# A change to a kernel

A Trainium2 kernel in raw Bass. Each change is traced through the code before it is run; then its result is given, and at the end why.

## The inputs

The reference program's inputs, by name, type and shape:

~~~text
L0_attn_a_h: float32 [8, 512, 128]
L0_attn_a_Wl: float32 [128, 128]
L0_attn_a_Wr: float32 [128, 128]
L0_attn_a_att_l: float32 [1, 16]
L0_attn_a_att_r: float32 [1, 16]
L0_attn_a_Wf: float32 [128, 128]
L0_attn_a_ln_gamma: float32 [128]
L0_attn_a_ln_beta: float32 [128]
L0_attn_b_Wq: float32 [128, 128]
L0_attn_b_Wk: float32 [128, 128]
L0_attn_b_Wv: float32 [128, 128]
L0_attn_b_Wo: float32 [128, 128]
L0_attn_b_bo: float32 [128]
L0_ffn_router_w: float32 [8, 128]
L0_ffn_w1: float32 [8, 128, 512]
L0_ffn_w2: float32 [8, 512, 128]
~~~

## The kernel

This version passes the check below. Parts that the changes do not touch are left out, as marked.

~~~python
from contextlib import ExitStack, contextmanager
import numpy as np
import concourse.bass as bass
from concourse import mybir
P = 128
D = 128
B, N = 8, 512
TILES = B * N // P
GT = N // P
GROUPS = TILES // GT
HA = 8
HDA = D // HA
HB = 16
HDB = D // HB
E = 8
FF = 512
FC = FF // P
TOPK = 2
SLOTS = B * N * TOPK
SGT = 4
SG = SGT * P
SGROUPS = SLOTS // SG
ST = SLOTS // P
EPS = 1e-5
PARTS = 3
# ... lines 26 to 30 left out
VW = HDB + 1
VC = 32
LANES = 4
# ... lines 34 to 36 left out
I32 = mybir.dt.int32
# ... lines 38 to 42 left out
        self.eng, self.sem, self.base, self.n = eng, sem, 0, 0
    def did(self, ins):
        ins.then_inc(self.sem, 1)
        self.n += 1
    def settle(self):
        self.eng.wait_ge(self.sem, self.base + self.n)
    @contextmanager
    def turn(self, i, per):
        start, self.base = self.n, i * per
        yield
        assert self.n - start == per, (self.n - start, per)
        self.n = start
    def after(self, turns, per):
        self.base, self.n = 0, self.n + turns * per
# ... lines 57 to 59 left out
def tables():
    p, t, k = np.arange(P), np.arange(TILES), np.arange(TOPK)
    f = np.float32
    c = {}
# ... lines 64 to 70 stand in the diff
    c["causal_t"] = (p[:, None] <= p[None, :]).astype(f)
    inv = (f(1.0) / np.power(f(10000.0), np.arange(0, HDB, 2, dtype=f) / f(HDB))).astype(f)
# ... lines 73 to 81 left out
def hybrid_block(nc, a, out):
    with ExitStack() as ctx:
        def sb(name, shape, dt=F32):
            return ctx.enter_context(nc.sbuf_tensor("sb_" + name, shape, dt))
        def sem(name):
            return ctx.enter_context(nc.semaphore(name))
        def sems(name, n):
            return [sem(f"{name}{k}") for k in range(n)]
        def psum(name, cols):
            return ctx.enter_context(nc.psum_tensor(name, [P, cols], F32))
# ... lines 92 to 108 stand in the diff
        x = sb("x", [P, TILES, D])
# ... lines 110 to 117 stand in the diff
        h = sb("h", [P, TILES, D])
        leaky = sb("leaky", [P, 2, N])
# ... lines 120 to 130 left out
        fh = sb("fh", [P, GROUPS, D])
        lg = sb("lg", [P, TILES, E])
# ... lines 133 to 138 left out
        took = sb("took", [P, TILES * E], BF16)
        tot = sb("tot", [P, E, TILES])
        onesf = sb("onesf", [P, E * TILES])
        incl = sb("incl", [P, E, TILES])
        posf = sb("posf", [P, TILES, E])
# ... lines 144 to 151 stand in the diff
        w2b = sb("w2b", [P, 2, FC, D])
        tcol = sb("tcol", [P, 4, SGT], I32)
        ecol = sb("ecol", [P, 4, SGT], I32)
        xg = sb("xg", [P, 4, SGT, D])
        xs = sb("xs", [P, 2, SG])
        hid = sb("hid", [P, FC, SG])
# ... lines 158 to 165 stand in the diff
        nm = sb("nm", [P, 2, QUAD])
        pb = yb[:].rearrange("p u t c -> p (u t c)").rearrange("p (b k j) -> p b k j", b=LANES, j=P)
# ... lines 168 to 182 left out
        const_in = sem("const_in")
        x_in = sems("x_in", 2)
        consts_made = sem("consts_made")
        pool_chain = sem("pool_chain")
# ... lines 187 to 197 stand in the diff
        fr_scaled = sem("fr_scaled")
        fills = sem("fills")
        leaky_ready = sem("leaky_ready")
        sr_done = sem("sr_done")
        attb_ready = sem("attb_ready")
# ... lines 203 to 206 left out
        lg_ready = {r: sem(f"lg_ready{r}") for r in (1, 3)}
# ... lines 208 to 213 stand in the diff
        we_ready = {r: sem(f"we_ready{r}") for r in (1, 3)}
        index_ready = {r: sem(f"index_ready{r}") for r in (1, 3)}
        w_in = {r: sems(f"w_in{r}_", 2) for r in (1, 3)}
        g_in = {r: sems(f"g_in{r}_", 4) for r in (1, 3)}
# ... lines 218 to 225 left out
        yb_in = {r: sems(f"yb_in{r}_", 2) for r in (1, 3)}
        x_done = {r: sem(f"x_done{r}") for r in (1, 3)}
        proj_ready = sem("proj_ready")
        rot_ready = sem("rot_ready")
        qk_ready = sem("qk_ready")
        part1 = sem("part1")
# ... lines 232 to 238 stand in the diff
        bo_added = sem("bo_added")
# ... lines 240 to 242 left out
        qk_in = sems("qk_in", GT)
# ... lines 244 to 260 left out
        out_done = sem("out_done")
# ... lines 262 to 267 stand in the diff
        TAKE_LAG, TURN_RES_LAG, NORM_LAG, OT_LAG, PROJ_LAG, ADD_LAG = 9, 9, 10, 11, 12, 12
# ... lines 269 to 276 left out
        def flat(ap):
            return ap.rearrange("p a d -> p (a d)")
        @block.sync
        def _(sp):
            xt = a["x"].rearrange("(t p) d -> p t d", p=P)
            for half in range(2):
                s = slice(half * TILES // 2, (half + 1) * TILES // 2)
                sp.dma_start(x[:, s, :], xt[:, s, :]).then_inc(x_in[half], 16)
            for k in C:
                sp.dma_start(C[k][:], a["c_" + k]).then_inc(const_in, 16)
# ... lines 287 to 307 stand in the diff
                def load_expert(e, u):
                    sp.dma_start(w1b[:, u], flat(w1r[:, tile(e), :])).then_inc(w_in[r][u], 16)
                    sp.dma_start(w2b[:, u], w2r[:, tile(e)].rearrange("f e c d -> f (e c) d")).then_inc(w_in[r][u], 16)
# ... lines 311 to 319 left out
                for u in range(2):
                    sp.wait_ge(w_in[r][u], 32 * (E // 2 + 1))
                yr = y_dram[n].rearrange("(t p k) d -> p t (k d)", p=P, k=TOPK)
                with sp.Fori(0, GROUPS // 2) as i:
                    for u in range(2):
                        g = i * 2 + u
# ... lines 326 to 341 stand in the diff
                    rows = slice(c * PARTS * HDB, (c + 1) * PARTS * HDB)
                    qsrc = q_dram[:, tile(t)].rearrange("a t d h n -> a (t d) (h n)")
                    ksrc = k_dram[c:c + 1, tile(t)].rearrange("c t d h n -> c (t d) (h n)")
                    sp.dma_start(qb[rows, j], qsrc).then_inc(qk_in[j], 16)
                    sp.dma_start(kb[rows, j + 1], ksrc.broadcast_to([PARTS, HDB, HB * P])).then_inc(qk_in[j], 16)
# ... lines 347 to 355 left out
            with sp.Fori(0, GROUPS) as g:
                sp.wait_ge(x_done[3], g + 3)
                sp.dma_start(ot[:, bass.ds(g * GT, GT), :], x[:, bass.ds(g * GT, GT), :]).then_inc(out_done, 16)
            sp.wait_ge(out_done, 16 * GROUPS)
        @block.gpsimd
        def _(pool):
            ch = Chain(pool, pool_chain)
# ... lines 363 to 400 stand in the diff
                    ch.did(pool.tensor_copy(ecol[:, k], entry_i[:, bass.ds(G * SGT, SGT)]))
# ... lines 402 to 406 left out
                def scatter(k):
                    for j in range(SGT):
                        pool.indirect_dma_start(y_dram[n], bass.IndirectOffsetOnAxis(ap=ecol[:, k, j:j + 1], axis=0),
                                                ys[:, k, j, :], None).then_inc(y_out[r][k], 16)
# ... lines 411 to 417 stand in the diff
                for k in range(2):
                    gather(k)
                def turn(i, last):
                    for k in range(4):
                        G = i * 4 + k
                        if not (last and k >= 2):
                            k2 = (k + 2) % 4
                            hold(xgT_ready[r], G + 3)
                            hold(ys_free[r], G + 3)
                            columns(G + 2, k2)
                            settle_hold()
                            gather(k2)
                        hold(ys_ready[r], G + 1)
                        scatter(k)
# ... lines 432 to 436 left out
                turn(turns - 1, True)
# ... lines 438 to 452 stand in the diff
            pool.wait_ge(v_copied, GROUPS)
# ... lines 454 to 472 left out
        def _(act):
            ch = Chain(act, act_chain)
            def hold(s, value):
                act.wait_ge(s, value)
                act.sem_inc(spacer["act"], 1)
# ... lines 478 to 495 left out
            def ffn(r):
                with act.Fori(0, GROUPS // 2) as i:
                    for u in range(2):
# ... lines 499 to 504 stand in the diff
                        act.activation(hid[:, c], bank[1 + c], ACT.Gelu).then_inc(gelu_done[r], 1)
# ... lines 506 to 512 left out
            for hh in range(HB):
# ... lines 514 to 534 stand in the diff
                    act.wait_ge(nm_ready, g0 * STEPS + s0 + 1)
                    for k in range(QUAD):
                        ins = act.activation(pb[:, s0 % LANES, k, :], ps_s[s0 % 2][:, 2 * k * P:(2 * k + 1) * P], ACT.Exp,
                                             bias=nm[:, s0 % 2, k:k + 1])
                    ins.then_inc(p_ready, 1)
# ... lines 540 to 551 left out
        def _(dve):
            chains = iter(dve_chain)
            def new_chain():
                return Chain(dve, next(chains))
# ... lines 556 to 587 stand in the diff
            dve.tensor_scalar(attpad[:, GROUPS * HA - HA:GROUPS * HA], C["head_of"][:], attr[:, 0:1], None, ALU.mult)\
                .then_inc(consts_made, 1)
# ... lines 590 to 606 stand in the diff
            ch.did(dve.reciprocal(prec[0:HAB, :], psum_row[0:HAB, :]))
            ch.settle()
            dve.tensor_scalar(pa[0:HAB, :], pa[0:HAB, :], prec[0:HAB, 0:1], None, ALU.mult).then_inc(a_dve, 1)
            dve.wait_ge(a_pe, 3)
            ch.did(dve.tensor_tensor(ctxm[:].rearrange("p (b h) -> p b h", h=HA),
                                     bank[7][:, 0:HAB].rearrange("p (b h) -> p b h", h=HA),
                                     C["head_of"][:].unsqueeze(1).broadcast_to([P, GROUPS, HA]), ALU.mult))
# ... lines 614 to 629 stand in the diff
                with ch.turn(i, 16):
                    for u in range(2):
                        g = i * 2 + u
                        for j in range(GT):
# ... lines 634 to 665 stand in the diff
                    ch.did(dve.tensor_reduce(top[:, c], lg[:], AX_X, ALU.max))
# ... lines 667 to 707 left out
                ch.settle()
# ... lines 709 to 726 stand in the diff
                    dve.wait_ge(xgT_ready[r], G + 5)
                    dve.tensor_copy(xs[:, u], bank[0]).then_inc(xs_ready[r], 1)
                def copy_y(G, k):
                    dve.wait_ge(ys_free[r], G + 1)
                    dve.wait_ge(y_ready[r], G + 1)
                    dve.tensor_copy(ys[:, k].rearrange("p a d -> p (a d)"), bank[5 + k % 2]).then_inc(ys_ready[r], 1)
                copy_x(0, 0)
                def turn(i, last):
                    for k in range(4):
                        G = i * 4 + k
                        if not (last and k == 3):
                            copy_x(G + 1, (k + 1) % 2)
                        copy_y(G, k)
# ... lines 740 to 744 left out
                with dve.Fori(0, GROUPS // 2) as i:
                    with ch.turn(i, 8):
                        for u in range(2):
# ... lines 748 to 754 left out
                            for j in range(GT):
                                t = g * GT + j
                                ins = dve.scalar_tensor_tensor(flat(x[:, tile(t), :]), yb[:, u, j, D:2 * D],
                                                               wts[:, 1, tile(t)], upd[:, u, j, :], ALU.mult, ALU.add)
# ... lines 759 to 776 stand in the diff
                sc = ps_s[par][:].rearrange("p (k w j) -> p k w j", w=2, j=P)
# ... lines 778 to 809 left out
        def _(pe):
            ident = C["ident"]
# ... lines 812 to 841 stand in the diff
                                    paT[:, j * HAB + b * HA:j * HAB + (b + 1) * HA], start=(j == 0), stop=(j == GT - 1))
            ins.then_inc(a_pe, 1)
            pe.wait_ge(a_act, 3)
            pe.matmul(bank[7][:, 0:HAB], W["WrT"][:], GT_sb[:], start=True, stop=True).then_inc(a_pe, 1)
            pe.wait_ge(a_dve, 3)
            for b in range(GROUPS):
                ins = pe.matmul(bank[b // GT][:, b % GT * D:(b % GT + 1) * D], ctxT[:, b:b + 1].broadcast_to([P, P]),
                                W["WfT"][:], start=True, stop=True)
                if b % GT == GT - 1:
                    ins.then_inc(a_pe, 1)
            def ffn(r):
# ... lines 853 to 878 stand in the diff
                    for j in range(SGT):
                        ins = pe.transpose(bank[0][:, j * P:(j + 1) * P], xg[:, k, j, :], ident[:])
                    ins.then_inc(xgT_ready[r], 1)
                pe.sem_inc(xgT_ready[r], 4)
                turn_tokens(0, 0)
                def turn(i, last):
                    for k in range(4):
                        G, u = i * 4 + k, k // 2
                        if k % 2 == 0:
                            pe.wait_ge(w_in[r][u], i * 32 + 32)
                        pe.wait_ge(xs_ready[r], G + 1)
                        for c in range(FC):
                            pe.matmul(bank[1 + c], w1b[:, u, c * P:(c + 1) * P], xs[:, k % 2], start=True, stop=True)\
                                .then_inc(h_ready[r], 1)
                        if not (last and k == 3):
                            turn_tokens(i + (k + 1) // 4, (k + 1) % 4)
                        for j in range(SGT):
                            for c in range(FC):
                                if j == 0:
                                    pe.wait_ge(gelu_done[r], G * FC + (c + 1))
                                ins = pe.matmul(bank[5 + k % 2][:, j * D:(j + 1) * D], hid[:, c, j * P:(j + 1) * P],
                                                w2b[:, u, c, :], start=(c == 0), stop=(c == FC - 1))
                        ins.then_inc(y_ready[r], 1)
                with pe.Fori(0, SGROUPS // 4 - 1) as i:
                    turn(i, False)
                turn(SGROUPS // 4 - 1, True)
# ... lines 905 to 921 stand in the diff
                    pe.wait_ge(qk_in[j], g * (16 * 2 * PARTS) + 16 * 2 * PARTS)
                if not isinstance(g, int) or g * STEPS + s >= 2:
                    pe.wait_ge(p_ready, g * STEPS + (s - 1))
                for k in range(QUAD):
                    hc = slice((q * QUAD + k) * P, (q * QUAD + k + 1) * P)
                    ins = pe.matmul(ps_s[s % 2][:, 2 * k * P:(2 * k + 2) * P].rearrange("p (w j) -> p w j", j=P),
# ... lines 928 to 956 left out
            def project(g, j):
                pe.wait_ge(oT_copied, g * GT + j + 1)
                pe.matmul(bank[6 + j % 2][:, P:2 * P], oT[:, j % 2], W["WoT"][:], start=True, stop=True).then_inc(wo_done, 1)
# ... lines 960 to 979 left out
    rows = np.arange(D).reshape(HB, HDB)
    swap = rows.reshape(HB, 2, HDB // 2)[:, ::-1].reshape(HB, HDB).T.reshape(-1)
    rows = rows.T.reshape(-1)
# ... lines 983 to 1002 left out
~~~

## The check

Each version is built for the chip and then run in the instruction-level simulator with its race detector on. The run must end, and the outputs must be finite and agree with the reference within bounds. A version can fail by a data race, a semaphore race, a deadlock, NaN or inf, wrong values, a read of memory that it has not written, or a refusal by the build. The simulator fills memory that was never written with NaN and refuses most reads of bytes that still belong to an earlier tile.

## Change 1, to the kernel above

~~~diff
--- before.py
+++ after.py
@@ -64,7 +64,8 @@
     c["ident"] = np.eye(P, dtype=f)
     c["before"] = (p[:, None] < p[None, :]).astype(f)
     c["iota"] = np.tile(np.arange(P, dtype=f), (P, 1))
-    c["entry"] = (TOPK * (P * t[None, None, :] + p[:, None, None]) + k[None, :, None]).astype(f).reshape(P, -1)
+    c["entry_p"] = (TOPK * p[:, None] + k[None, :]).astype(f)
+    c["entry_t"] = np.tile(t.astype(f), (P, 1))
     c["order"] = np.tile((E - np.arange(E)).astype(f), (P, 1))
     c["head_of"] = (p[:, None] // HDA == np.arange(HA)[None, :]).astype(f)
     c["causal"] = (p[None, :] <= p[:, None]).astype(np.int32)
@@ -92,17 +93,16 @@
         ps_s = [psum("ps_s0", 1024), psum("ps_s1", 1024)]
         bank = [ps_s[0][:, 0:512], ps_s[0][:, 512:1024], ps_s[1][:, 0:512], ps_s[1][:, 512:1024]]
         bank += [psum(f"bank{k}", 512)[:, :] for k in range(4, 8)]
-        c_shapes = {"ident": P, "before": P, "iota": P, "entry": TOPK * TILES, "order": E, "head_of": HA,
+        c_shapes = {"ident": P, "before": P, "iota": P, "entry_p": TOPK, "entry_t": TILES, "order": E, "head_of": HA,
                     "causal_t": P, "cosq": N, "sinq": N, "cosk": N, "sink": N}
         C = {k: sb("c_" + k, [P, w]) for k, w in c_shapes.items()}
         causal = sb("causal", [P, P], I32)
         W = {k: sb(k, [P, D]) for k in ("WrT", "WfT", "WqT", "WqrT", "WkT", "WkrT", "WvT", "WoT")}
-        rwT = sb("rwT", [P, E])
+        rwT = sb("rwT", [P, P])
         attr = sb("attr", [P, 1])
         gamma = sb("gamma", [P, D])
         beta = sb("beta", [P, D])
         bo = sb("bo", [P, D])
-        neghalf = sb("neghalf", [P, TILES])
         zeros = sb("zeros", [P, 512])
         ones_bf = sb("ones_bf", [P, P], BF16)
         before_bf = sb("before_bf", [P, P], BF16)
@@ -110,8 +110,10 @@
         mean = sb("mean", [P, TILES])
         vareps = sb("vareps", [P, TILES])
         rstd = sb("rstd", [P, TILES])
-        stat6 = sb("stat6", [P, GT, 6])
-        mv = sb("mv", [P, GT, 2])
+        root = sb("root", [P, TILES])
+        seed = sb("seed", [P, TILES], I32)
+        stat6 = sb("stat6", [P, 2 * GT, 6])
+        mv = sb("mv", [P, 2 * GT, 2])
         xn = sb("xn", [P, 2, GT, D])
         xnT = sb("xnT", [P, 2, GT * P])
         upd = sb("upd", [P, 2, GT, D])
@@ -144,8 +146,10 @@
         pos = sb("pos", [P, TOPK, TILES])
         pos_i = sb("pos_i", [P, 2, TOPK * TILES], I32)
         pos_hl = sb("pos_hl", [P, 2, TOPK * TILES])
-        hot_lo = sb("hot_lo", [P, 2, TOPK, P])
-        hot_hi = sb("hot_hi", [P, 2, TOPK, ST])
+        hot_lo = sb("hot_lo", [P, 2, TOPK, GT, P], BF16)
+        hot_hi = sb("hot_hi", [P, 2, TOPK, GT, ST], BF16)
+        hot_en = sb("hot_en", [P, 2, TOPK, GT, 2, ST], BF16)
+        entry_pt = sb("entry_pt", [P, 2 * ST])
         entry_i = sb("entry_i", [P, ST], I32)
         token_i = sb("token_i", [P, ST], I32)
         w1b = sb("w1b", [P, 2, FF])
@@ -158,8 +162,9 @@
         ys = sb("ys", [P, 4, SGT, D])
         yb = sb("yb", [P, 2, GT, TOPK * D])
         rot = hid[:].rearrange("p (m c) n -> p m c n", m=2)
-        qk = sb("qk", [P, 2, N])
-        part = sb("part", [P, 2, PARTS, N], BF16)
+        qk = yb[:].rearrange("p u t c -> p u (t c)").rearrange("p u (m n) -> p u m n", n=N)
+        part = [v[:].rearrange("p a b c -> p (a b c)").bitcast(BF16)[:, 0:2 * PARTS * N]
+                .rearrange("p (m c n) -> p m c n", m=2, c=PARTS) for v in (xg, ys)]
         vE = sb("vE", [P, TILES + 1, HB * VW])
         qb = h[:].rearrange("p t d -> p (t d)").bitcast(BF16).rearrange("p (j c) -> p j c", j=GT)
         kb = sb("kb", [P, GT + 1, HB * P], BF16)
@@ -187,11 +192,9 @@
         act_chain = sem("act_chain")
         dve_chain = [sem(f"dve_chain{k}") for k in range(12)]
         spacer = {e: sem("spacer_" + e) for e in ("pool", "act", "dve")}
-        stats_done = sems("stats_done", 5)
-        rstd_ready = sems("rstd_ready", 5)
         xn_ready = sems("xn_ready", 4)
-        xn_saved = sems("xn_saved", 4)
-        xn_out = {r: sem(f"xn_out{r}") for r in (1, 3)}
+        h_kept = sem("h_kept")
+        xn_out = {r: sems(f"xn_out{r}_", 2) for r in (1, 3)}
         xT_ready = sems("xT_ready", 4)
         xnT_ready = sems("xnT_ready", 4)
         fr_ready = sem("fr_ready")
@@ -208,6 +211,9 @@
         lg_read = {r: sem(f"lg_read{r}") for r in (1, 3)}
         took_ready = {r: sem(f"took_ready{r}") for r in (1, 3)}
         rank_ready = {r: sem(f"rank_ready{r}") for r in (1, 3)}
+        hi_ready = {r: sem(f"hi_ready{r}") for r in (1, 3)}
+        en_ready = {r: sem(f"en_ready{r}") for r in (1, 3)}
+        ent_ready = {r: sem(f"ent_ready{r}") for r in (1, 3)}
         hot_ready = {r: sem(f"hot_ready{r}") for r in (1, 3)}
         hot_used = {r: sem(f"hot_used{r}") for r in (1, 3)}
         wd_ready = {r: sem(f"wd_ready{r}") for r in (1, 3)}
@@ -232,7 +238,7 @@
         rest1 = sem("rest1")
         part2 = sem("part2")
         part3 = sem("part3")
-        parts_out = sem("parts_out")
+        parts_out = sems("parts_out", 2)
         parts_free = sem("parts_free")
         v_ready = sem("v_ready")
         v_copied = sem("v_copied")
@@ -262,6 +268,18 @@
         xnT_read = {0: fr_ready, 1: lg_ready[1], 2: v_ready, 3: lg_ready[3]}
         block = ctx.enter_context(nc.Block())
         NCONST = len(C) + 1 + len(W) + 5
+        def by_group(eng, body, tail):
+            for g in range(2):
+                body(g, g)
+            with eng.Fori(1, GROUPS // 2) as i:
+                for u in range(2):
+                    body(i * 2 + u, u)
+            for g in range(GROUPS, GROUPS + tail):
+                body(g, g % 2)
+        def have(g, lag):
+            return not isinstance(g, int) or 0 <= g - lag < GROUPS
+        def later(g):
+            return not isinstance(g, int) or g >= 2
         def tile(t):
             return bass.ds(t, 1)
         TURN_LAG, WEIGH_LAG = 2, 5
@@ -287,21 +305,18 @@
             sp.dma_start(causal[:], a["c_causal"]).then_inc(const_in, 16)
             for k in W:
                 sp.dma_start(W[k][:], a[k]).then_inc(const_in, 16)
-            sp.dma_start(rwT[:], a["rwT"]).then_inc(const_in, 16)
+            sp.dma_start(rwT[:, 0:E], a["rwT"]).then_inc(const_in, 16)
             sp.dma_start(attr[:], a["attr"]).then_inc(const_in, 16)
             for dst, k in ((gamma, "gamma"), (beta, "beta"), (bo, "bo")):
                 sp.dma_start(dst[:], a[k].broadcast_to([P, D])).then_inc(const_in, 16)
             def ffn(r):
                 n = r // 2
-                sp.sem_inc(xn_saved[r], 2)
                 rows = xn_dram[n].rearrange("(t p) d -> p t d", p=P)
                 with sp.Fori(0, GROUPS // 2) as i:
                     for u in range(2):
                         g = i * 2 + u
                         sp.wait_ge(xn_ready[r], g + 1)
-                        sp.dma_start(rows[:, bass.ds(g * GT, GT), :], xn[:, u]).then_inc(xn_out[r], 16)
-                        sp.wait_ge(xn_out[r], g * 16 + 16)
-                        sp.sem_inc(xn_saved[r], 1)
+                        sp.dma_start(rows[:, bass.ds(g * GT, GT), :], xn[:, u]).then_inc(xn_out[r][u], 16)
                 sp.sem_inc(ys_free[r], 4)
                 w1r = a["w1"].rearrange("e d f -> d e f")
                 w2r = a["w2"].rearrange("e (c f) d -> f e c d", f=P)
@@ -326,16 +341,28 @@
                         sp.wait_ge(x_done[r], g + 1)
                         sp.dma_start(yb[:, u], yr[:, bass.ds(g * GT, GT), :]).then_inc(yb_in[r][u], 16)
             ffn(1)
-            sp.sem_inc(parts_free, 1)
+            sp.sem_inc(parts_free, 2)
             src = (q_dram, k_dram)
-            with sp.Fori(0, GROUPS) as g:
-                sp.wait_ge(part3, g * 2 + 4)
+            GROUP_OUT = 16 * 2 * PARTS
+            def store_parts(i, u):
+                sp.wait_ge(part3, i * 4 + (2 * u + 6))
                 for m in range(2):
                     for c in range(PARTS):
-                        dst = src[m][c].rearrange("t d h n -> (d h) t n")[:, bass.ds(g * GT, GT), :]
-                        sp.dma_start(dst, part[:, m, c, :].rearrange("p (t n) -> p t n", n=P)).then_inc(parts_out, 16)
-                sp.wait_ge(parts_out, g * (16 * 2 * PARTS) + 16 * 2 * PARTS)
+                        dst = src[m][c].rearrange("t d h n -> (d h) t n")[:, bass.ds((i * 2 + u) * GT, GT), :]
+                        sp.dma_start(dst, part[u][:, m, c, :].rearrange("p (t n) -> p t n", n=P))\
+                            .then_inc(parts_out[u], 16)
+            def stored(i, u):
+                sp.wait_ge(parts_out[u], i * GROUP_OUT + GROUP_OUT)
                 sp.sem_inc(parts_free, 1)
+            store_parts(0, 0)
+            with sp.Fori(0, GROUPS // 2 - 1) as i:
+                store_parts(i, 1)
+                stored(i, 0)
+                store_parts(i + 1, 0)
+                stored(i, 1)
+            store_parts(GROUPS // 2 - 1, 1)
+            for u in range(2):
+                stored(GROUPS // 2 - 1, u)
             def load_qk(g, j):
                 t = g * GT + j
                 for c in range(PARTS):
@@ -363,38 +390,41 @@
             def hold(s, value):
                 pool.wait_ge(s, value)
                 pool.sem_inc(spacer["pool"], 1)
-            pool.memset(neghalf[:], -0.5).then_inc(consts_made, 1)
+            pool.memset(rwT[:, E:P], 0.0).then_inc(consts_made, 1)
             pool.memset(zeros[:], 0.0).then_inc(consts_made, 1)
             pool.memset(ones_bf[:], 1.0).then_inc(consts_made, 1)
             pool.memset(onesf[:], 1.0).then_inc(consts_made, 1)
             pool.memset(attpad[:], 0.0).then_inc(consts_made, 1)
-            def make_rstd(r):
-                pool.wait_ge(stats_done[r], GROUPS)
-                pool.tensor_tensor(rstd[:], vareps[:], neghalf[:], ALU.pow).then_inc(rstd_ready[r], 1)
             pool.wait_ge(consts_made, 7)
             pool.wait_ge(const_in, 16 * NCONST)
-            make_rstd(0)
-            pool.sem_inc(xn_saved[0], 2)
             with pool.Fori(0, GROUPS // 2) as i:
                 for u in range(2):
                     g = i * 2 + u
+                    hold(xn_ready[0], g + 1)
+                    pool.tensor_copy(h[:, bass.ds(g * GT, GT), :], xn[:, u]).then_inc(h_kept, 1)
                     hold(sr_done, g + 1)
                     pool.tensor_copy(attb[:, u], attpad[:, bass.ds(GROUPS * HA - HA - g * HA, GROUPS * HA)])\
                         .then_inc(attb_ready, 1)
-                    hold(xn_ready[0], g + 1)
-                    pool.tensor_copy(h[:, bass.ds(g * GT, GT), :], xn[:, u]).then_inc(xn_saved[0], 1)
             pool.tensor_tensor(x[:], x[:], beta[:].unsqueeze(1).broadcast_to([P, TILES, D]), ALU.add)\
                 .then_inc(beta_added, 1)
-            make_rstd(4)
             def ffn(r):
                 n = r // 2
-                make_rstd(r)
                 if r == 1:
+                    pool.wait_ge(xn_ready[1], 1)
                     pool.memset(vE[:], 1.0).then_inc(fills, 1)
                     pool.memset(qb, 1.0).then_inc(fills, 1)
                     pool.memset(kb[:], 0.0).then_inc(fills, 1)
                     pool.memset(vp[:], 0.0).then_inc(fills, 1)
                     pool.memset(vd[:], 0.0).then_inc(fills, 1)
+                with pool.Fori(0, GROUPS // 2) as i:
+                    for u in range(2):
+                        g = i * 2 + u
+                        hold(hot_used[r], g + 1)
+                        hold(hi_ready[r], g + 1)
+                        pool.tensor_tensor(
+                            hot_en[:, u, :, :, 1, :], hot_hi[:, u],
+                            C["entry_t"][:, bass.ds(g * GT, GT)].unsqueeze(1).unsqueeze(3)
+                            .broadcast_to([P, TOPK, GT, ST]), ALU.mult).then_inc(ent_ready[r], 1)
                 pool.wait_ge(index_ready[r], 1)
                 def columns(G, k):
                     ch.did(pool.tensor_copy(tcol[:, k], token_i[:, bass.ds(G * SGT, SGT)]))
@@ -411,7 +441,8 @@
                 def settle_hold():
                     ch.settle()
                     pool.sem_inc(spacer["pool"], 1)
-                pool.wait_ge(xn_saved[r], GROUPS + 2)
+                for u in range(2):
+                    pool.wait_ge(xn_out[r][u], 16 * (GROUPS // 2))
                 for k in range(2):
                     columns(k, k)
                 ch.settle()
@@ -438,15 +469,18 @@
                 for k in range(4):
                     pool.wait_ge(y_out[r][k], 16 * SGT * turns)
             ffn(1)
-            make_rstd(2)
-            pool.sem_inc(part3, 2)
-            with pool.Fori(0, GROUPS) as g:
-                for m in range(2):
-                    pool.wait_ge(part1, g * 2 + m + 1)
-                    pool.tensor_tensor(qk[:, m], qk[:, m], part[:, m, 0], ALU.subtract).then_inc(rest1, 1)
-                for m in range(2):
-                    pool.wait_ge(part2, g * 2 + m + 1)
-                    pool.tensor_tensor(part[:, m, 2], qk[:, m], part[:, m, 1], ALU.subtract).then_inc(part3, 1)
+            pool.sem_inc(part3, 4)
+            def rests(g, u):
+                if have(g, 0):
+                    for m in range(2):
+                        pool.wait_ge(part1, g * 2 + m + 1)
+                        pool.tensor_tensor(qk[:, u, m], qk[:, u, m], part[u][:, m, 0], ALU.subtract).then_inc(rest1, 1)
+                if have(g, 1):
+                    for m in range(2):
+                        pool.wait_ge(part2, g * 2 + m - 1)
+                        pool.tensor_tensor(part[1 - u][:, m, 2], qk[:, 1 - u, m], part[1 - u][:, m, 1], ALU.subtract)\
+                            .then_inc(part3, 1)
+            by_group(pool, rests, 1)
             pool.wait_ge(xn_ready[2], GROUPS)
             pool.tensor_tensor(x[:], x[:], bo[:].unsqueeze(1).broadcast_to([P, TILES, D]), ALU.add)\
                 .then_inc(bo_added, 1)
@@ -499,6 +533,15 @@
                         copy_xT(r, i * 2 + u, u)
                 act.wait_ge(wd_ready[r], 1)
                 act.activation(wts[:, 1], wts[:, 1], ACT.Exp).then_inc(we_ready[r], 1)
+                with act.Fori(0, GROUPS // 2) as i:
+                    for u in range(2):
+                        g = i * 2 + u
+                        act.wait_ge(hot_used[r], g + 1)
+                        act.wait_ge(hi_ready[r], g + 1)
+                        for c in range(TOPK):
+                            ins = act.activation(hot_en[:, u, c, :, 0, :], hot_hi[:, u, c], ACT.Copy,
+                                                 scale=C["entry_p"][:, c:c + 1])
+                        ins.then_inc(en_ready[r], 1)
                 with act.Fori(0, SGROUPS) as G:
                     for c in range(FC):
                         act.wait_ge(h_ready[r], G * FC + (c + 1))
@@ -514,21 +557,24 @@
                 act.dma_start(kb[KROWS:KR1, 0, hh * P:(hh + 1) * P], pT[0:1, 0, :].bitcast(BF16)[:, 0:P]).then_inc(mark_in, 16)
             act.wait_ge(mark_in, 16 * (HB + 1))
             act.sem_inc(mark_ready, 1)
-            with act.Fori(0, GROUPS // 2) as i:
-                for u in range(2):
-                    g = i * 2 + u
+            def project(g, u):
+                if have(g, 0):
                     copy_xT(2, g, u)
-                    hold(v_ready, g + 3)
+                if have(g, 1):
+                    hold(v_ready, g + 2)
                     act.activation(
-                        vE[:, bass.ds(g * GT + 1, GT), :].rearrange("p t (h c) -> p (t h) c", c=VW)[:, :, 0:HDB],
-                        bank[6 + u].rearrange("p (th c) -> p th c", c=HDB), ACT.Copy).then_inc(v_copied, 1)
+                        vE[:, bass.ds((g - 1) * GT + 1, GT), :].rearrange("p t (h c) -> p (t h) c", c=VW)[:, :, 0:HDB],
+                        bank[6 + (1 - u)].rearrange("p (th c) -> p th c", c=HDB), ACT.Copy).then_inc(v_copied, 1)
+                if have(g, 2):
                     for m in range(2):
-                        act.wait_ge(parts_free, g + 1)
-                        act.wait_ge(qk_ready, g * 2 + m + 1)
-                        act.activation(part[:, m, 0], qk[:, m], ACT.Copy).then_inc(part1, 1)
+                        act.wait_ge(rest1, g * 2 + m - 3)
+                        act.activation(part[u][:, m, 1], qk[:, u, m], ACT.Copy).then_inc(part2, 1)
+                if have(g, 1):
                     for m in range(2):
-                        act.wait_ge(rest1, g * 2 + m + 1)
-                        act.activation(part[:, m, 1], qk[:, m], ACT.Copy).then_inc(part2, 1)
+                        act.wait_ge(parts_free, g)
+                        act.wait_ge(qk_ready, g * 2 + m - 1)
+                        act.activation(part[1 - u][:, m, 0], qk[:, 1 - u, m], ACT.Copy).then_inc(part1, 1)
+            by_group(act, project, 2)
             def slot(g, s):
                 g0, s0, there = step_at(g, s, 0)
                 if there:
@@ -556,32 +602,49 @@
             def hold(s, value):
                 dve.wait_ge(s, value)
                 dve.sem_inc(spacer["dve"], 1)
-            def stats(ch, src, g, done):
-                for j in range(GT):
-                    ch.did(dve.bn_stats(stat6[:, j, :], flat(src[:, tile(g * GT + j), :])))
+            def stats(ch, src, i):
+                for j in range(2 * GT):
+                    ch.did(dve.bn_stats(stat6[:, j, :], flat(src[:, tile(i * 2 * GT + j), :])))
                 ch.settle()
                 dve.sem_inc(spacer["dve"], 1)
-                for j in range(GT):
+                for j in range(2 * GT):
                     ch.did(dve.bn_aggr(mv[:, j, :], stat6[:, j, :]))
                 ch.settle()
-                dve.sem_inc(spacer["dve"], 1)
-                ch.did(dve.tensor_copy(mean[:, bass.ds(g * GT, GT)], mv[:, :, 0]))
-                dve.tensor_scalar(vareps[:, bass.ds(g * GT, GT)], mv[:, :, 1], EPS, None, ALU.add).then_inc(done, 1)
-            def norm(r, extra):
-                dve.wait_ge(rstd_ready[r], 1)
-                with dve.Fori(0, GROUPS // 2) as i:
-                    for u in range(2):
-                        g = i * 2 + u
-                        dve.wait_ge(xT_ready[r], g + 1)
-                        if r != 2:
-                            dve.wait_ge(xn_saved[r], g + 1)
+                cols = bass.ds(i * 2 * GT, 2 * GT)
+                ch.did(dve.tensor_scalar(mean[:, cols], mv[:, :, 0], 1.0, None, ALU.mult))
+                ch.did(dve.tensor_scalar(vareps[:, cols], mv[:, :, 1], EPS, None, ALU.add))
+            def make_rstd(ch):
+                ch.settle()
+                ch.did(dve.tensor_scalar(seed[:], vareps[:].bitcast(I32), 1, None, ALU.logical_shift_right))
+                ch.settle()
+                ch.did(dve.tensor_scalar(rstd[:].bitcast(I32), seed[:], -1.0, float(0x5F3759DF), ALU.mult, ALU.add))
+                ch.settle()
+                for _ in range(4):
+                    ch.did(dve.tensor_tensor(root[:], rstd[:], rstd[:], ALU.mult))
+                    ch.settle()
+                    ch.did(dve.scalar_tensor_tensor(root[:], root[:], -0.5, vareps[:], ALU.mult, ALU.mult))
+                    ch.settle()
+                    ch.did(dve.scalar_tensor_tensor(rstd[:], root[:], 1.5, rstd[:], ALU.add, ALU.mult))
+                    ch.settle()
+            def norm(r, post, lag):
+                def body(g, u):
+                    if have(g, 0):
+                        if later(g):
+                            dve.wait_ge(xT_ready[r], g + 1)
+                            if r == 0:
+                                dve.wait_ge(h_kept, g - 1)
+                            if r in (1, 3):
+                                dve.wait_ge(xn_out[r][u], out_count(g, u))
                         for j in range(GT):
                             t = g * GT + j
                             ins = dve.tensor_scalar(xn[:, u, j, :], flat(x[:, tile(t), :]), mean[:, tile(t)],
                                                     rstd[:, tile(t)], ALU.subtract, ALU.mult)
                         ins.then_inc(xn_ready[r], 1)
-                        if extra:
-                            extra(i, g, u)
+                    if have(g, lag):
+                        post(g - lag, (u - lag) % 2)
+                def out_count(g, u):
+                    return g * 8 - 8 * u
+                by_group(dve, body, lag)
             dve.wait_ge(consts_made, 5)
             dve.wait_ge(const_in, 16 * NCONST)
             dve.tensor_copy(before_bf[:], C["before"][:]).then_inc(consts_made, 1)
@@ -590,17 +653,18 @@
             ch = new_chain()
             for half in range(2):
                 dve.wait_ge(x_in[half], 16)
-                with dve.Fori(half * GROUPS // 2, (half + 1) * GROUPS // 2) as g:
-                    with ch.turn(g, 9):
-                        stats(ch, x, g, stats_done[0])
-            ch.after(GROUPS, 9)
-            def leaky_part(i, g, u):
-                dve.wait_ge(sr_done, g + 1)
-                dve.wait_ge(fr_ready, g + 3)
+                with dve.Fori(half * GROUPS // 4, (half + 1) * GROUPS // 4) as i:
+                    with ch.turn(i, 18):
+                        stats(ch, x, i)
+            ch.after(GROUPS // 2, 18)
+            make_rstd(ch)
+            def leaky_part(G, u):
+                dve.wait_ge(sr_done, G + 1)
+                dve.wait_ge(fr_ready, G + 3)
                 dve.tensor_scalar(leaky[:, u], bank[2 + u], 0.01, None, ALU.mult).then_inc(fr_scaled, 1)
-                dve.wait_ge(fr_scaled, g + 1)
+                dve.wait_ge(fr_scaled, G + 1)
                 dve.tensor_tensor(leaky[:, u], leaky[:, u], bank[2 + u], ALU.max).then_inc(leaky_ready, 1)
-            norm(0, leaky_part)
+            norm(0, leaky_part, 1)
             dve.wait_ge(sr_done, GROUPS + 2)
             dve.tensor_reduce(nmax[0:HAB, :], bank[4][0:HAB, :], AX_X, ALU.max, negate=True).then_inc(a_dve, 1)
             dve.wait_ge(a_act, 1)
@@ -614,16 +678,19 @@
             ch.settle()
             dve.tensor_reduce(ctxT[:], ctxm[:].rearrange("p (b h) -> p b h", h=HA), AX_X, ALU.add).then_inc(a_dve, 1)
             dve.wait_ge(a_act, 5)
-            dve.wait_ge(xn_saved[0], GROUPS + 2)
+            dve.wait_ge(h_kept, GROUPS)
             ch = new_chain()
-            with dve.Fori(0, GROUPS) as g:
-                with ch.turn(g, 10):
-                    hg = h[:, bass.ds(g * GT, GT), :]
-                    ch.did(dve.tensor_tensor(hg, hg, fh[:, tile(g), :].broadcast_to([P, GT, D]), ALU.add))
+            with dve.Fori(0, GROUPS // 2) as i:
+                with ch.turn(i, 20):
+                    for u in range(2):
+                        g = i * 2 + u
+                        hg = h[:, bass.ds(g * GT, GT), :]
+                        ch.did(dve.tensor_tensor(hg, hg, fh[:, tile(g), :].broadcast_to([P, GT, D]), ALU.add))
                     ch.settle()
                     dve.sem_inc(spacer["dve"], 1)
-                    stats(ch, h, g, stats_done[4])
-            dve.wait_ge(rstd_ready[4], 1)
+                    stats(ch, h, i)
+            ch.after(GROUPS // 2, 20)
+            make_rstd(ch)
             dve.wait_ge(beta_added, 1)
             ch = new_chain()
             with dve.Fori(0, GROUPS // 2) as i:
@@ -634,32 +701,34 @@
                             t = g * GT + j
                             ch.did(dve.scalar_tensor_tensor(upd[:, u, j, :], flat(h[:, tile(t), :]), mean[:, tile(t)],
                                                             gamma[:], ALU.subtract, ALU.mult))
-                        ch.settle()
+                    ch.settle()
+                    for u in range(2):
+                        g = i * 2 + u
                         for j in range(GT):
                             t = g * GT + j
                             ch.did(dve.scalar_tensor_tensor(flat(x[:, tile(t), :]), upd[:, u, j, :], rstd[:, tile(t)],
                                                             flat(x[:, tile(t), :]), ALU.mult, ALU.add))
+                    ch.settle()
             ch.after(GROUPS // 2, 16)
-            ch.settle()
-            def all_stats(r):
+            def all_stats():
                 ch = new_chain()
-                with dve.Fori(0, GROUPS) as g:
-                    with ch.turn(g, 9):
-                        stats(ch, x, g, stats_done[r])
-                ch.after(GROUPS, 9)
-                ch.settle()
+                with dve.Fori(0, GROUPS // 2) as i:
+                    with ch.turn(i, 18):
+                        stats(ch, x, i)
+                ch.after(GROUPS // 2, 18)
+                make_rstd(ch)
             def bc(ap, n):
                 return ap.unsqueeze(2).broadcast_to([P, TILES, n])
             def order():
                 return C["order"][:].unsqueeze(1).broadcast_to([P, TILES, E])
             def ffn(r):
-                all_stats(r)
-                def keep_logits(i, g, u):
-                    dve.wait_ge(lg_ready[r], g + 3)
-                    dve.tensor_scalar(lg[:, bass.ds(g * GT, GT), :],
-                                      bank[2 + u][:, 0:GT * E].rearrange("p (t e) -> p t e", e=E), 1.0, None, ALU.mult)\
+                all_stats()
+                def keep_logits(G, u):
+                    dve.wait_ge(lg_ready[r], G + 3)
+                    dve.tensor_scalar(lg[:, bass.ds(G * GT, GT), :],
+                                      bank[2 + u].rearrange("p (t e) -> p t e", t=GT)[:, :, 0:E], 1.0, None, ALU.mult)\
                         .then_inc(lg_read[r], 1)
-                norm(r, keep_logits)
+                norm(r, keep_logits, 2)
                 ch = new_chain()
                 dve.wait_ge(lg_read[r], GROUPS + 2)
                 for c in range(TOPK):
@@ -709,18 +778,23 @@
                 ch.did(dve.reciprocal(wts[:, 0], den[:]))
                 ch.settle()
                 ch.did(dve.tensor_tensor(wts[:, 1], wts[:, 1], wts[:, 0], ALU.mult))
-                with dve.Fori(0, TILES // 2) as i:
+                with dve.Fori(0, GROUPS // 2) as i:
                     for u in range(2):
-                        t = i * 2 + u
-                        dve.wait_ge(hot_used[r], t + 1)
-                        for c in range(TOPK):
-                            col = bass.ds(c * TILES + t, 1)
-                            dve.tensor_scalar(hot_lo[:, u, c], C["iota"][:], pos_hl[:, 1, col], None, ALU.is_equal)
-                            ins = dve.tensor_scalar(hot_hi[:, u, c], C["iota"][:, 0:ST], pos_hl[:, 0, col],
-                                                    C["entry"][:, col], ALU.is_equal, ALU.mult)
-                        ins.then_inc(hot_ready[r], 1)
-                dve.wait_ge(hot_used[r], TILES + 2)
-                ch.did(dve.tensor_copy(entry_i[:], bank[6][:, 0:ST]))
+                        g = i * 2 + u
+                        at = bass.ds(g * GT, GT)
+                        def place(part, n):
+                            v = pos_hl[:, part].rearrange("p (k t) -> p k t", k=TOPK)[:, :, at]
+                            return v.unsqueeze(3).broadcast_to([P, TOPK, GT, n])
+                        def count(n):
+                            return C["iota"][:, 0:n].unsqueeze(1).unsqueeze(1).broadcast_to([P, TOPK, GT, n])
+                        dve.wait_ge(hot_used[r], g + 1)
+                        dve.tensor_tensor(hot_hi[:, u], count(ST), place(0, ST), ALU.is_equal).then_inc(hi_ready[r], 1)
+                        dve.tensor_tensor(hot_lo[:, u], count(P), place(1, P), ALU.is_equal).then_inc(hot_ready[r], 1)
+                dve.wait_ge(hot_used[r], GROUPS + 2)
+                ch.did(dve.tensor_copy(entry_pt[:], bank[6][:, 0:2 * ST]))
+                ch.settle()
+                ch.did(dve.scalar_tensor_tensor(entry_i[:], entry_pt[:, ST:2 * ST], float(TOPK * P), entry_pt[:, 0:ST],
+                                                ALU.mult, ALU.add))
                 ch.settle()
                 dve.tensor_scalar(token_i[:], entry_i[:], 1, None, ALU.logical_shift_right).then_inc(index_ready[r], 1)
                 def copy_x(G, u):
@@ -759,18 +833,18 @@
                             ins.then_inc(x_done[r], 1)
                 dve.wait_ge(x_done[r], GROUPS + 2)
             ffn(1)
-            all_stats(2)
-            def rotate(i, g, u):
+            all_stats()
+            def rotate(G, u):
                 for m, (cos, sin) in enumerate((("cosq", "sinq"), ("cosk", "sink"))):
                     for c, tab in enumerate((cos, sin)):
-                        dve.wait_ge(proj_ready, g * 4 + 2 * m + c + 1)
+                        dve.wait_ge(proj_ready, G * 4 + 2 * m + c + 1)
                         dve.tensor_tensor(rot[:, m, c], bank[2 + 2 * m + c], C[tab][:], ALU.mult).then_inc(rot_ready, 1)
+                dve.wait_ge(part3, G * 2 + 2)
                 for m in range(2):
-                    dve.wait_ge(rot_ready, g * 4 + 2 * m + 6)
-                    dve.wait_ge(part3, g * 2 + m + 1)
-                    dve.tensor_tensor(qk[:, m], rot[:, m, 0], rot[:, m, 1], ALU.add).then_inc(qk_ready, 1)
+                    dve.wait_ge(rot_ready, G * 4 + 2 * m + 6)
+                    dve.tensor_tensor(qk[:, u, m], rot[:, m, 0], rot[:, m, 1], ALU.add).then_inc(qk_ready, 1)
             dve.sem_inc(rot_ready, 4)
-            norm(2, rotate)
+            norm(2, rotate, 1)
             def softmax(g, s):
                 par = s % 2
                 hold(s_ready, g * STEPS + s + 1)
@@ -812,30 +886,34 @@
             pe.wait_ge(const_in, 16 * NCONST)
             pe.wait_ge(consts_made, 7)
             def transposed(r, g, u):
+                if later(g):
+                    pe.wait_ge(xnT_ready[r], g - 1)
                 pe.wait_ge(xn_ready[r], g + 1)
                 for j in range(GT):
                     ins = pe.transpose(bank[u][:, j * P:(j + 1) * P], xn[:, u, j, :], ident[:])
                 ins.then_inc(xT_ready[r], 1)
-                pe.wait_ge(xnT_ready[r], g + 1)
             pe.sem_inc(xT_ready[0], 2)
             pe.sem_inc(fr_ready, 2)
             pe.matmul(bank[4][0:HAB, :], zeros[:, 0:HAB], zeros[:, :], start=True, stop=True)
             pe.sem_inc(sr_done, 2)
-            with pe.Fori(0, GROUPS // 2) as i:
-                for u in range(2):
-                    g = i * 2 + u
+            def additive(g, u):
+                if have(g, 0):
                     transposed(0, g, u)
-                    pe.matmul(bank[2 + u], W["WrT"][:], xnT[:, u], start=True, stop=True).then_inc(fr_ready, 1)
-                    pe.wait_ge(attb_ready, g + 1)
-                    pe.wait_ge(leaky_ready, g + 1)
+                if have(g, 1):
+                    pe.wait_ge(xnT_ready[0], g)
+                    pe.matmul(bank[2 + (1 - u)], W["WrT"][:], xnT[:, 1 - u], start=True, stop=True).then_inc(fr_ready, 1)
+                if have(g, 2):
+                    pe.wait_ge(attb_ready, g - 1)
+                    pe.wait_ge(leaky_ready, g - 1)
                     pe.matmul(bank[4][0:HAB, :], attb[:, u], leaky[:, u], start=False, stop=True,
                               skip_group_check=True).then_inc(sr_done, 1)
+            by_group(pe, additive, 2)
             pe.wait_ge(a_dve, 2)
             for j in range(GT):
                 ins = pe.transpose(bank[5][:, j * HAB:(j + 1) * HAB], pa[0:HAB, j * P:(j + 1) * P], ident[0:HAB, 0:HAB])
             ins.then_inc(a_pe, 1)
             pe.wait_ge(a_act, 2)
-            pe.wait_ge(xn_saved[0], GROUPS + 2)
+            pe.wait_ge(h_kept, GROUPS)
             for b in range(GROUPS):
                 for j in range(GT):
                     ins = pe.matmul(bank[6][:, b * HA:(b + 1) * HA], h[:, b * GT + j, :],
@@ -853,26 +931,32 @@
                 pe.sem_inc(xT_ready[r], 2)
                 pe.sem_inc(lg_ready[r], 2)
                 pe.sem_inc(lg_read[r], 2)
+                def logits(g, u):
+                    if have(g, 0):
+                        transposed(r, g, u)
+                    if have(g, 1):
+                        pe.wait_ge(xnT_ready[r], g)
+                        pe.wait_ge(lg_read[r], g)
+                        for j in range(GT):
+                            ins = pe.matmul(bank[2 + (1 - u)][:, j * P:(j + 1) * P], xnT[:, 1 - u, j * P:(j + 1) * P],
+                                            rwT[:], start=True, stop=True)
+                        ins.then_inc(lg_ready[r], 1)
+                by_group(pe, logits, 1)
+                pe.wait_ge(took_ready[r], 1)
+                pe.matmul(bank[4][:, 0:TILES * E], before_bf[:], took[:], start=True, stop=True)
+                pe.matmul(bank[5][:, 0:TILES * E], ones_bf[:], took[:], start=True, stop=True).then_inc(rank_ready[r], 1)
+                pe.matmul(bank[6][:, 0:2 * ST], zeros[:, 0:P], zeros[:, 0:2 * ST], start=True, stop=True)
+                pe.sem_inc(hot_used[r], 2)
                 with pe.Fori(0, GROUPS // 2) as i:
                     for u in range(2):
                         g = i * 2 + u
-                        transposed(r, g, u)
-                        pe.wait_ge(lg_read[r], g + 1)
-                        for j in range(GT):
-                            ins = pe.matmul(bank[2 + u][:, j * E:(j + 1) * E], xnT[:, u, j * P:(j + 1) * P], rwT[:],
-                                            start=True, stop=True)
-                        ins.then_inc(lg_ready[r], 1)
-                pe.wait_ge(took_ready[r], 1)
-                pe.matmul(bank[4][:, 0:TILES * E], before_bf[:], took[:], start=True, stop=True)
-                pe.matmul(bank[5][:, 0:TILES * E], ones_bf[:], took[:], start=True, stop=True).then_inc(rank_ready[r], 1)
-                pe.matmul(bank[6][:, 0:ST], zeros[:, 0:P], zeros[:, 0:ST], start=True, stop=True)
-                pe.sem_inc(hot_used[r], 2)
-                with pe.Fori(0, TILES // 2) as i:
-                    for u in range(2):
-                        pe.wait_ge(hot_ready[r], i * 2 + u + 1)
+                        for s in (hot_ready[r], en_ready[r], ent_ready[r]):
+                            pe.wait_ge(s, g + 1)
                         for c in range(TOPK):
-                            ins = pe.matmul(bank[6][:, 0:ST], hot_lo[:, u, c], hot_hi[:, u, c], start=False, stop=True,
-                                            skip_group_check=True)
+                            for j in range(GT):
+                                ins = pe.matmul(bank[6][:, 0:2 * ST], hot_lo[:, u, c, j],
+                                                hot_en[:, u, c, j].rearrange("p a b -> p (a b)"),
+                                                start=False, stop=True, skip_group_check=True)
                         ins.then_inc(hot_used[r], 1)
                 def turn_tokens(i, k):
                     pe.wait_ge(g_in[r][k], i * (16 * SGT) + 16 * SGT)
@@ -905,17 +989,22 @@
             ffn(1)
             pe.sem_inc(xT_ready[2], 2)
             pe.sem_inc(v_ready, 2)
-            with pe.Fori(0, GROUPS // 2) as i:
-                for u in range(2):
-                    g = i * 2 + u
+            def projections(g, u):
+                if have(g, 0):
                     transposed(2, g, u)
+                if have(g, 1):
+                    G, v = g - 1, 1 - u
+                    pe.wait_ge(xnT_ready[2], g)
                     for m, k in enumerate(("WqT", "WqrT", "WkT", "WkrT")):
-                        pe.wait_ge(rot_ready, g * 4 + m + 1)
-                        pe.matmul(bank[2 + m], W[k][:], xnT[:, u], start=True, stop=True).then_inc(proj_ready, 1)
+                        pe.wait_ge(rot_ready, G * 4 + m + 1)
+                        pe.matmul(bank[2 + m], W[k][:], xnT[:, v], start=True, stop=True).then_inc(proj_ready, 1)
+                    if not isinstance(G, int) or G >= 2:
+                        pe.wait_ge(v_copied, G - 1)
                     for j in range(GT):
-                        ins = pe.matmul(bank[6 + u][:, j * D:(j + 1) * D], xnT[:, u, j * P:(j + 1) * P], W["WvT"][:],
+                        ins = pe.matmul(bank[6 + v][:, j * D:(j + 1) * D], xnT[:, v, j * P:(j + 1) * P], W["WvT"][:],
                                         start=True, stop=True)
                     ins.then_inc(v_ready, 1)
+            by_group(pe, projections, 1)
             def scores(g, s):
                 j, q = divmod(s, NQUAD)
                 if q == 0:
~~~

### Trace

**Step 1. Inventory, in diff order.**
- `tables`: `entry` becomes `entry_p` [P,2] and `entry_t` [P,32].
- SBUF: `rwT` widens to [P,P], `neghalf` goes, and `root` and `seed` are new. `stat6` and `mv` double. `hot_lo` and `hot_hi` become bf16 by group, with `hot_en` and `entry_pt` new. `qk` now lies over `yb`, and `part` over `xg` and `ys`.
- Semaphores: `stats_done`, `rstd_ready` and `xn_saved` go. `h_kept`, `hi_ready`, `en_ready` and `ent_ready` arrive, and `xn_out` and `parts_out` split by slot.
- Helpers: `by_group`, `have`, `later`.
- SP: xn stores without an inner wait; part stores double-buffered.
- Pool: pow removed, h copy moved, `ent` product added, `rests` skewed.
- ACT: `en` product, skewed `project`.
- DVE: two-group stats, Newton rstd, lagged `norm`, grouped one-hots, `rotate` by slot.
- PE: skewed `additive`, `logits`, `projections`; grouped index matmuls.

**Step 2. Space and aliases.** Removed: 4096 (qk) + 6144 (part) + 3072 (old hots) + 384 = 13696 bytes. Added: 4096 + 2048 + 4096 (hots) + 512 + 136 + 480 + 256 + 128 = 11752. The total shrinks. `yb` holds 1024 floats per u, exactly m=2 by n=512. `xg` holds 2048 floats, or 4096 bf16, and 3072 are used.

**Step 3. Loop helper.** GROUPS is 8. `by_group` gives g=0, 1, then `i*2+u` for i=1..3 (2..7), then 8 and, for tail 2, 9. `have` is always true in the loop, where g≥2 covers lag 2. At g=8 `have(8,0)` is false and `have(8,1)` true. `(u - lag) % 2` gives G's parity each time.

**Step 4. Constants.** Does the `rwT` memset collide with its DMA? Columns 8..127 and 0..7 are disjoint. PE waits for both `const_in` and `consts_made` 7. Pool still makes five increments and DVE two. NCONST follows `len(C)`.

**Step 5. Stats and rstd.** One turn is 8 `bn_stats` + 8 `bn_aggr` + 2 = 18. Halves run i=0..1 and 2..3, eight tiles a turn, which matches `x_in`. The h loop is 2+18=20. The update loop is 8+8=16. `after` then gives 72, 80, 64.
In `make_rstd`, y0 is the bits' shift subtracted from the magic constant. The arithmetic is fp32, as the Trainium skill's vector engine page states, so the seed loses about 64 units, harmless before four Newton steps. The step is root=y², root·(−0.5)·v, (root+1.5)·y: correct. Every dependent pair has a `settle`, and the last precedes `norm`.

**Step 6. xn slots.** For g≥2 DVE waits `xT_ready` g+1; with 2 preset that is transposes through g−2. r=0 adds `h_kept` g−1, the same groups. For r=1, g=2 waits 8·2=16, g=3 waits 24−8=16, g=7 waits 48: three stores of slot 1. Only one store per slot is in flight.
Are g=0,1 safe unwaited? Before r=1, `h_kept` GROUPS and `sr_done` GROUPS+2 were awaited. Before r=2, pool awaited `xn_out` 64 on both slots before gathering, and DVE consumed the results. Before r=3, DVE saw every `proj_ready`, after the transposes. This closes.

**Step 7. Additive pipeline.** PE step g does transpose g, fr g−1, sr g−2. fr for g−1 overwrites the bank read by leaky g−3; PE's step g−1 already waited `leaky_ready` ≥ g−2, covering it. DVE leaky(G) needs fr(G) at PE step G+1, which needs norm(G+1), issued before leaky(G). Pool at g copies h first, then waits for `sr_done` g+1, through g−2, done in PE step g. No cycle. Pool's beta addition follows `xn_ready[0]` = 8, so the reads of x are over. The later fill of `qb` (over h) waits `xn_ready[1]` ≥ 1, after DVE's settled update.

**Step 8. Router.** PE logits(G) waits `lg_read` = G+1, freeing G−2. DVE lag 2 reads G in step G+2; PE needs only G−2 from DVE step G. The bank view [P,4,128] sliced to 8 columns matches output at `j*P`.

**Step 9. Index matmul.** For g=0 `hot_used` is 2, at least 1. DVE writes hi and lo; ACT writes half 0, Pool half 1 of `hot_en`; PE waits all three at g+1. At g=2, `hot_used` 3 requires PE's group 0, which required both readers of `hot_hi[0]`. Final wait 10 = 2+8.
Are values exact in bf16? `entry_p` ≤ 255, `entry_t` ≤ 31: yes. The sum 256t+2p+k equals the old entry. Bank 6 is cleared over columns 0..127 by the `start=True` zero matmul, so bits stay set. Operands have at most three free dims (k,t,n), which `s3s3d3_tt` admits. Pool touches SBUF only. ACT's scale is a [P,1] fp32 operand, a form the Trainium skill's ScalarE page gives. DVE's wait before a dynamically sliced `tensor_tensor` carries no spacer. Neither did the former `tensor_scalar` with a dynamic column; whether the builder distinguishes the two is not shown.

**Step 10. Projections.** PE waits `rot_ready` 4G+m+1, which with 4 preset means G−1's read of that bank. `v_copied` G−1 frees bank 6+v of G−2. ACT waits `v_ready` g+2 for g−1: right with 2 preset.
DVE writes `qk[u]` after `part3` ≥ 2G+2, with 4 preset, groups through G−2. ACT part1(g−1) waits `parts_free` g, stored through g−3, and `qk_ready` 2g+m−1. Part2(g−2) waits `rest1` 2g+m−3. Pool's part3(g−1) waits `part2` 2g+m−1. All match.
Cycle check at g=4: ACT part1(3) needs qk(3), needing part3 through 1, made at Pool step 2 from part2(1) at ACT step 3. It precedes.

**Step 11. Stores.** `store_parts(i,u)` waits 4i+2u+6 = 4+2(2i+u)+2. Group 2i+2 needs the store of 2i, signalled by `stored(i,0)` before `store_parts(i+1,0)`. `stored(3,u)` waits 384 = 4·96 on each slot before any `load_qk`, so DRAM is ordered as well.

**Step 12. Alias lifetimes.** First part writes follow `parts_free`, raised by SP after `ffn(1)`, and `qk_ready`, raised by DVE after its yb reads. Pool has awaited all `y_out` scatters. In `ffn(3)` Pool gathers into `xg` only after `index_ready[3]`, behind attention and so behind the stores. This closes.

**Step 13. Weighing.** No fault was found. The riskiest access is `part` over `ys` and `xg`, closed by `pe`-side consumption plus `sp.sem_inc(parts_free, 2)` after `ffn(1)`. The remaining doubt is builder limits and unseen lines. A pass is forecast.

Verdict before the run: it passes the check (chance of passing: 80 in 100).

### Result

The version deadlocked.

~~~text
DeadlockException: Deadlock detected!
simulate(): machine quiescent with 14 timeline(s) still parked — deadlock:
  Core 0: ACT waits for SP, SP waits for PL, PL waits for ACT.
  The program has branches, so an instruction said to be still to come may never run.
  Core 0: ACT is stuck at I-1778 (RegisterAlu, just before kernel.py:576): parts_free (Sem221) is 2 and must be >= 3. SP I-241 (EventSemaphore, just before kernel.py:352) would add 1, but comes 10 instructions after I-6883, where SP is stuck; 3 more instructions would add to it.
  Core 0: SP is stuck at I-6883 (FusedRegOps, just before kernel.py:352): part3 (Sem218) is 6 and must be >= 8. PL I-1022 (TensorTensor, kernel.py:481) would add 1, but comes 4 instructions after I-1014, where PL is stuck; 5 more instructions would add to it.
  Core 0: PL is stuck at I-1014 (TensorTensor, kernel.py:477): part1 (Sem215) is 4 and must be >= 5. ACT I-1744 (Activation, kernel.py:576) adds 1 on each pass of its loop, and ACT is stuck in 
~~~

## Trying a fix

The message gives a ring of three. ACT waits for `parts_free` 3 before the first copy of group 2; SP, at 2, adds it only in `stored(0, 0)`, which stands behind `store_parts(0, 1)`. There SP waits for `part3` 8, the preset 4 plus groups 0 and 1; it is 6. Pool adds group 1's in `rests` at g=2, but first waits for `part1` 5, the first copy of group 2. That is the one ACT holds back; the last entry is cut. ACT itself runs `part2` of group g-2 before `part1` of g-1, so group 1's second part is already ordered ahead. The change's Pool order, `have(g, 0)` before `have(g, 1)`, sets it off. A repair can finish group g-1 before it waits for group g. Waiting for each store earlier in SP would also do, but would give up its overlapping stores.

~~~diff
--- before.py
+++ after.py
@@ -472,8 +472,4 @@
             pool.sem_inc(part3, 4)
             def rests(g, u):
-                if have(g, 0):
-                    for m in range(2):
-                        pool.wait_ge(part1, g * 2 + m + 1)
-                        pool.tensor_tensor(qk[:, u, m], qk[:, u, m], part[u][:, m, 0], ALU.subtract).then_inc(rest1, 1)
                 if have(g, 1):
                     for m in range(2):
@@ -481,4 +477,8 @@
                         pool.tensor_tensor(part[1 - u][:, m, 2], qk[:, 1 - u, m], part[1 - u][:, m, 1], ALU.subtract)\
                             .then_inc(part3, 1)
+                if have(g, 0):
+                    for m in range(2):
+                        pool.wait_ge(part1, g * 2 + m + 1)
+                        pool.tensor_tensor(qk[:, u, m], qk[:, u, m], part[u][:, m, 0], ALU.subtract).then_inc(rest1, 1)
             by_group(pool, rests, 1)
             pool.wait_ge(xn_ready[2], GROUPS)
~~~

Pool now finishes group g-1 from `part2`, which ACT issues before `part1` of group g. SP can then store group 1 and free slot 0, and the same holds for every later group. `rest1` of group g-1 still precedes the `part2` that needs it. Counts, edge groups and space do not change, and the two halves touch different slots. What remains is the part of the run the deadlock hid: attention over the aliased buffers and the second feed-forward pass. Chance of passing: 82 in 100.

The patched version failed with a data race.

~~~text
RaceCondition: Single-core race (core 0)
WRITE(sb_hid) without proper synchronization with prior op READ(sb_hid) which is DVE instruction #727, but this WRITE is only synchronized with DVE instructions through #726.
Prior Instruction I-3944 : DVE TensorTensor wait:S[rot_ready]>=R[DVE_tmp_3941] out=[dt.float32@sb_yb_set:[[2048, 128], [1, 512]]] in=[dt.float32@sb_hid_set:[[2048, 128], [1, 512]], dt.float32@sb_hid_set+512:[[2048, 128], [1, 512]]] op=AluOpType.add  update:S[qk_ready]++1
Current Instruction I-3952 : DVE TensorTensor wait:S[proj_ready]>=29 out=[dt.float32@sb_hid_set:[[2048, 128], [1, 512]]] in=[dt.float32@ps_s1_set:[[1024, 128], [1, 512]], dt.float32@sb_c_cosq_set:[[512, 128], [1, 512]]] op=AluOpType.mult  update:S[rot_ready]++1
~~~

### A second try, on top of the first

The deadlock is gone, and a data race it hid now shows. `proj_ready` 29 is 4·7+1, so the WRITE is the first product of `rotate(7, 1)` into `rot`, which lies over `hid`. The READ, with `hid` offsets 0 and 512 and a register wait, is group 6's `qk` addition for m=0. One `rot` buffer serves all groups. Up to group 6 the order comes by a detour: DVE issues `norm` of G+1 after the addition of G-1, PE's `transposed` awaits it through `xn_ready[2]`, and only then projects G. Group 7 has no `norm(8)`, so nothing links them. ACT's `part1` copies await `qk_ready`, but the skewed `project` copies `xT` too early for that to help. Change 1's lag in `norm(2, rotate, 1)` sets it off. DVE must await group G-1's two additions before the products; waiting on `qk_ready` in `rotate` says so for every group.

~~~diff
--- before.py
+++ after.py
@@ -836,4 +836,6 @@
             all_stats()
             def rotate(G, u):
+                if not isinstance(G, int) or G >= 1:
+                    dve.wait_ge(qk_ready, G * 2)
                 for m, (cos, sin) in enumerate((("cosq", "sinq"), ("cosk", "sink"))):
                     for c, tab in enumerate((cos, sin)):
~~~

`qk_ready` gains two per group and has no preset, so 2G means that both additions through group G-1 have read `rot`. They stand earlier in DVE's own order, so no ring can form, and later increments follow the wait. Group 0 needs none. The other tail accesses keep their waits: `rot_ready`, `v_copied`, `part3` and `parts_free`. Attention and the second feed-forward pass are still unrun, which is the main risk. Chance of passing: 82 in 100.

The patched version passed the check.

The run bears out both orders: Pool ends group g-1 before it waits for group g, and DVE waits for the last additions before it rewrites `rot`. The first try's list of what the deadlock had hidden was too short: it left out the rest of the projection loop, where the race lay. The patch cures both faults and keeps the skewed steps and overlapped stores. The `qk_ready` wait is slightly wider than needed: for m=0, `G * 2 - 1` would do. No run tested it without the `rests` swap, and the patched version was not run on a chip.

## Why change 1 failed

For the deadlock the rule comes from the code: an engine's wait holds back everything behind it in its stream. Before the change Pool ended a group's `part3` before it waited for the next group's `part1`, so the ring could not form. A chip would hang too, because no schedule can satisfy these waits; the Trainium skill's page on debugging hangs lists unsatisfiable waits as a cause.

The second fault has its own rule: a buffer that a compute instruction reads may be rewritten only once a wait, direct or through other engines, or an explicit drain covers that read, and issue order on DVE did not count as that in the check. Before the change two chains covered `rot`. ACT awaited the previous group's `qk_ready` before its next `copy_xT`, which the projections need; the body of `copy_xT` is left out, so that it raises `xnT_ready` is inferred from its name and the printed waits. DVE also issued `norm` of a group after the previous group's additions, and PE transposed that group before projecting it. The skew in `project` removed the first chain; the lag of `rotate` left the second without a member for the last group.

The trace in hindsight. Step 10 went wrong. Its cycle check says group 1's `part3` is "made at Pool step 2 from part2(1) at ACT step 3. It precedes." It assumed that Pool reaches that block freely, although `pool.wait_ge(part1, g * 2 + m + 1)` stood in front of it in `rests`.

Step 11 noted that `stored(i,0)` comes before `store_parts(i+1,0)`, but never asked what stands before `stored(i,0)`: `store_parts(i, 1)`. Steps 10 and 11 were each closed alone; joined at `parts_free`, they show the cycle from printed lines.

Step 10 also took `rot_ready` as leave to overwrite a projection bank, which is right, but did not ask what lets the products overwrite `rot` itself. Tracing group 7, where no `norm` is left to run, would have shown the gap.

Step 13 then closed its riskiest access with "`pe`-side consumption", a phrase that no earlier step had established. The byte totals of Step 2, recounted, hold.

To carry over. When a loop is skewed across engines and a store is double-buffered, start at the first trip that exceeds the preset credits. Then follow the release backwards through every wait issued ahead of it on each engine, not only through its data producers. Check the tail trips separately for every buffer that the loop reuses: a chain that ran through a stage which has already ended no longer orders anything.
